# A change to a kernel

A Trainium2 kernel in Tile for eight cores. Each change is traced through the code before it is run; then its result is given, and at the end why.

## The inputs

From the reference program:

~~~python
kernel_name = 'mk_perceiver_d1_seqx_r4_5c6122'
~~~

The reference program's inputs, by name, type and shape, before any split over the cores:

~~~text
x: bfloat16 [8, 64, 256]
ctx_1024: bfloat16 [8, 1601, 256]
L0_xattn_Wq: bfloat16 [256, 256]
L0_xattn_bq: bfloat16 [256]
L0_xattn_Wk: bfloat16 [256, 256]
L0_xattn_bk: bfloat16 [256]
L0_xattn_Wv: bfloat16 [256, 256]
L0_xattn_bv: bfloat16 [256]
L0_xattn_Wo: bfloat16 [256, 256]
L0_xattn_bo: bfloat16 [256]
L0_attn_key: bfloat16 [4, 512, 256]
L0_attn_value: bfloat16 [4, 512, 256]
L0_attn_in_proj_weight: bfloat16 [768, 256]
L0_attn_out_proj_weight: bfloat16 [256, 256]
L0_ffn_Wg: bfloat16 [256, 8]
L0_ffn_bg: bfloat16 [8]
L0_ffn_W1: bfloat16 [8, 256, 1024]
L0_ffn_b1: bfloat16 [8, 1024]
L0_ffn_W2: bfloat16 [8, 1024, 256]
L0_ffn_b2: bfloat16 [8, 256]
~~~

## The kernel

This version passes the check below.

~~~python
from concourse import mybir
from concourse.libnrt import PhysicalAddress, get_dma_mask_from_physical, logical_to_physical_core_id
BF = mybir.dt.bfloat16
F32 = mybir.dt.float32
ACT = mybir.ActivationFunctionType
ALU = mybir.AluOpType
AX = mybir.AxisListType
NCH = 13
GROUPS = ([0], [1, 2, 3], [4], [5, 6], [7], [8], [9, 10], [11, 12])
VGROUPS = ([0, 1], [2, 3], [4, 5], [6, 7], [8, 9], [10, 11], [12])
def input_shard_spec():
    b = (("core_a", "core_b", "hbm"), None, None)
    return {"x": b, "ctx_1024": b}
def kernel(tc, ins, outs):
    nc = tc.nc
    out = outs[0]
    with (
        tc.sbuf_pool(name="const", bufs=1) as cp,
        tc.sbuf_pool(name="big", bufs=1) as bp,
        tc.sbuf_pool(name="work", bufs=3) as wp,
        tc.psum_pool(name="ps_s", bufs=4) as ps_s,
        tc.psum_pool(name="ps_a", bufs=1) as ps_a,
        tc.psum_pool(name="ps_m", bufs=3) as ps_m,
    ):
        body(tc, nc, ins, out, cp, bp, wp, ps_s, ps_a, ps_m)
def kp_of(ch):
    return 128 if ch < 12 else 65
def body(tc, nc, ins, out, cp, bp, wp, ps_s, ps_a, ps_m):
    V, S, P, T, D = nc.vector, nc.scalar, nc.gpsimd, nc.tensor, nc.sync
    order = tc.manual_schedule(engines={T.engine, V.engine, S.engine, P.engine})
    order.__enter__()
    wz = cp.tile([128, 128], BF, name="wz")
    V.memset(wz[:], 0.0)
    bqk = cp.tile([128, 2, 256], BF, name="bqk")
    V.memset(bqk[:], 0.0)
    ident = cp.tile([128, 128], BF, name="ident")
    V.memset(ident[:], 0.0)
    ones = cp.tile([128, 128], BF, name="ones")
    V.memset(ones[:], 1.0)
    bmask = cp.tile([128, 8, 64], BF, name="bmask")
    V.memset(bmask[:], 0.25)
    eps = cp.tile([128, 1], F32, name="eps")
    V.memset(eps[:], 1e-5)
    va, va_t = {}, {}
    for sub in VGROUPS:
        t = bp.tile([128, 2, 16, 17], BF, name=f"va{sub[0]}")
        V.memset(t[:, :, :, 16:17], 1.0)
        va_t[sub[0]] = t
        for i, ch in enumerate(sub):
            va[ch] = t[:, i]
    b2 = cp.tile([128, 256], BF, name="b2")
    V.memset(b2[:], 0.0)
    b1 = cp.tile([128, 8, 128], BF, name="b1")
    V.memset(b1[:], 0.0)
    def load_t(name, ap):
        t = bp.tile([128, 2, ap.shape[0]], BF, name=name)
        D.dma_start_transpose(out=t[:], in_=ap)
        return t
    x_sb = bp.tile([64, 256], BF, name="x_sb")
    D.dma_start(out=x_sb[:], in_=ins["x"][0])
    wk = bp.tile([128, 2, 256], BF, name="wk")
    S.dma_start(out=wk[:], in_=ins["L0_xattn_Wk"].rearrange("(c p) i -> p c i", p=128))
    wq = bp.tile([128, 2, 256], BF, name="wq")
    P.dma_start(out=wq[:], in_=ins["L0_xattn_Wq"].rearrange("(c p) i -> p c i", p=128))
    P.affine_select(out=ident[:], in_=ident[:], compare_op=ALU.not_equal, fill=1.0, base=0,
                    pattern=[[-1, 128]], channel_multiplier=1)
    P.dma_start(out=bqk[0:1, 0].rearrange("o (j a d) -> o j a d", a=2, d=16), in_=ins["L0_xattn_bq"].rearrange("(o a j d) -> o j a d", o=1, a=2, d=16))
    P.dma_start(out=bqk[0:1, 1].rearrange("o (j a d) -> o j a d", a=2, d=16), in_=ins["L0_xattn_bk"].rearrange("(o a j d) -> o j a d", o=1, a=2, d=16))
    bv = cp.tile([128, 256], BF, name="bv")
    P.dma_start(out=bv[:], in_=ins["L0_xattn_bv"].rearrange("(o d) -> o d", o=1).to_broadcast([128, 256]))
    S.preload_act_table_set("natural_log_exp_and_others")
    cin = ins["ctx_1024"][0]
    ctxT = {}
    lateT = {}
    ctxT[0] = load_t("ctxT0", cin[0:512])
    wvT = load_t("wvT", ins["L0_xattn_Wv"][:, :])
    ctxT[4] = load_t("ctxT4", cin[512:1024])
    ctxT[8] = bp.tile([128, 2, 592], BF, name="ctxT8")
    D.dma_start_transpose(out=ctxT[8][:, :, 0:576], in_=cin[1024:1600])
    with nc.allow_non_contiguous_dma(reason="the last key, transposed"):
        D.dma_start(out=ctxT[8][:, :, 576:577], in_=cin[1600:1601].rearrange("o (k p) -> p k o", p=128))
    w1, w2 = [], []
    def load_expert(e):
        a = bp.tile([128, 2, 1024], BF, name=f"w1_{e}")
        D.dma_start(out=a[:], in_=ins["L0_ffn_W1"][e].rearrange("(k p) h -> p k h", p=128))
        w1.append(a)
        a = bp.tile([128, 8, 256], BF, name=f"w2_{e}")
        D.dma_start(out=a[:], in_=ins["L0_ffn_W2"][e].rearrange("(j p) d -> p j d", p=128))
        w2.append(a)
    lateT["woT"] = load_t("woT", ins["L0_xattn_Wo"][:, :])
    load_expert(0)
    wiT = load_t("wiT", ins["L0_attn_in_proj_weight"][:, :])
    load_expert(1)
    lateT["wo2T"] = load_t("wo2T", ins["L0_attn_out_proj_weight"][:, :])
    for e in range(2, 8):
        load_expert(e)
    P.affine_select(out=bmask[:], in_=bmask[:], compare_op=ALU.is_ge, fill=0.0, base=0,
                    pattern=[[-16, 8], [0, 64]], channel_multiplier=1)
    P.affine_select(out=bmask[:], in_=bmask[:], compare_op=ALU.is_ge, fill=0.0, base=15,
                    pattern=[[16, 8], [0, 64]], channel_multiplier=-1)
    state = {"first": True, "safe": False}
    chk = cp.tile([128, 2, 8], F32, name="chk")
    def bank(dtype=F32, cols=512):
        return ps_m.tile([128, cols], dtype, tag="m", name="mbank")
    def copy(eng, o, i):
        if eng is S:
            S.activation(o, i, ACT.Copy)
        else:
            eng.tensor_copy(o, i)
    def transpose_w(src, name, eng):
        dst = bp.tile([128, 2, 256], BF, name=name)
        ps = bank(BF, 512)
        pv = ps[:].rearrange("p (k c o) -> p k c o", k=2, c=2)
        for k in range(2):
            for c in range(2):
                T.transpose(pv[:, k, c], src[:, c, k * 128:(k + 1) * 128], ident[:])
        for k in range(2):
            copy(eng, dst[:, k].rearrange("p (j a d) -> p a j d", a=2, d=16), ps[:, k * 256:(k + 1) * 256].rearrange("p (a j d) -> p a j d", a=2, d=16))
        return dst
    def warm(n, dst=None):
        if state["safe"]:
            return
        if dst is None:
            ps = bank(F32, 128)
            for _ in range(n):
                T.matmul(ps[:], wz[:], wz[:], start=True, stop=True)
        else:
            for _ in range(n):
                T.matmul(dst[:, 0:128], wz[:], wz[:], start=False, stop=False, skip_group_check=True)
    def stats(xin):
        st = wp.tile([64, 6], F32, tag="st", name="st")
        V.bn_stats(st[:], xin)
        mv = wp.tile([64, 2], F32, tag="mv", name="mv")
        V.bn_aggr(mv[:], st[:])
        lv = wp.tile([64, 1], F32, tag="lv", name="lv")
        S.activation(lv[:], mv[:, 1:2], ACT.Ln, bias=eps[0:64])
        rs = wp.tile([64, 1], F32, tag="rs", name="rs")
        S.activation(rs[:], lv[:], ACT.Exp, scale=-0.5)
        xc = wp.tile([64, 256], BF, tag="xc", name="xc")
        V.tensor_scalar(xc[:], xin, mv[:, 0:1], None, op0=ALU.subtract)
        dg = wp.tile([64, 64], BF, tag="dg", name="dg")
        V.tensor_scalar(dg[:], ident[0:64, 0:64], rs[:], None, op0=ALU.mult)
        return xc, dg
    def xpose(xc_dg, name, dup=False, dst=None):
        xc, dg = xc_dg
        ps = bank(F32, 128)
        pv = ps[:].rearrange("p (k t) -> p k t", k=2)
        for k in range(2):
            T.matmul(pv[:, k], xc[:, k * 128:(k + 1) * 128], dg[:], start=True, stop=True)
        xT = bp.tile([128, 2, 64], BF, name=name)[:] if dst is None else dst
        V.tensor_copy(xT, pv)
        if not dup:
            return xT
        xd = bp.tile([128, 2, 2, 64], BF, name=name + "d")
        S.activation(xd[:], pv.unsqueeze(2).to_broadcast([128, 2, 2, 64]), ACT.Copy)
        return xT, xd
    def attend_out(a, which, wT, X, before):
        V.reciprocal(chk[:, which], a[:, :, 0, 16])
        for i in range(2):
            rows = slice(64 * i, 64 * i + 64)
            V.tensor_tensor(oz[i][rows], a[rows, :, i, 0:16], chk[rows, which].unsqueeze(2).to_broadcast([64, 8, 16]), op=ALU.mult)
        before()
        for i in range(2):
            ps = bank(F32, 64)
            T.matmul(ps[:], oz[i][:].rearrange("p j d -> p (j d)"), i2[:, 0:64], start=True, stop=True)
            copy((S, V)[i], oT[i][:, 0:64], ps[:])
        if X is None:
            X = ps_a.tile([128, 512], F32, tag="acc", name="X")
            T.matmul(X[:, 256:512], i2[:], xbo[:], start=True, stop=False, skip_group_check=True)
        for i in range(2):
            T.matmul(X[:, 256:512], oT[i][:], wT[:, i], start=False, stop=False, skip_group_check=True)
        return X
    KT, KTg = {}, {}
    def keysT(ch, k, n):
        g = min(ch // 4 * 4, 8)
        return ctxT[g][:, k, (ch - g) * 128:(ch - g) * 128 + n]
    acc = ps_a.tile([128, 8, 2, 17], F32, tag="acc", name="acc")
    def next_s():
        return ps_s.tile([128, 512], F32, tag="s", name="s")
    bkf = cp.tile([128, 2], F32, name="bkf")
    def note(chs, c, t):
        KTg[chs[0], c] = t
        for i, ch in enumerate(chs):
            KT[ch, c] = t[:, 128 * i:128 * i + kp_of(ch)]
    def g_keys2(chs):
        n = sum(kp_of(ch) for ch in chs)
        ps = bank(F32, 2 * n)
        pv = ps[:].rearrange("p (c n) -> p c n", c=2)
        for c in range(2):
            for k in range(2):
                T.matmul(pv[:, c], wkT[:, k, c * 128:(c + 1) * 128], keysT(chs[0], k, n), start=(k == 0), stop=(k == 1))
        t = bp.tile([128, 2, n], BF, name=f"KT{chs[0]}")
        V.tensor_tensor(t[:], pv, bkf[:].unsqueeze(2).to_broadcast([128, 2, n]), op=ALU.add)
        for c in range(2):
            note(chs, c, t[:, c])
    def g_keys(chs, c, eng, ps=None, wait=False):
        n = sum(kp_of(c) for c in chs)
        ps = bank() if ps is None else ps
        for k in range(2):
            T.matmul(ps[:, 0:n], wkT[:, k, c * 128:(c + 1) * 128], keysT(chs[0], k, n), start=(k == 0), stop=(k == 1))
        t = bp.tile([128, n], BF, name=f"KT{chs[0]}_{c}")
        note(chs, c, t[:])
        def evacuate():
            if eng is S:
                S.activation(t[:], ps[:, 0:n], ACT.Identity, bias=bkf[:, c:c + 1])
            else:
                V.tensor_tensor(t[:], ps[:, 0:n], bkf[:, c:c + 1].to_broadcast([128, n]), op=ALU.add)
        if wait:
            return evacuate
        evacuate()
    def g_values(sub):
        kp = kp_of(sub[0])
        m = len(sub)
        ps = bank()
        pv = ps[:].rearrange("p (j h d) -> p j h d", j=2, d=16)
        for j, ch in enumerate(sub):
            for k in range(2):
                T.matmul(ps[0:kp, j * 256:(j + 1) * 256], keysT(ch, k, kp), wvT[:, k], start=(k == 0), stop=(k == 1))
        dst = va_t[sub[0]][0:kp, 0:m, :, 0:16]
        V.tensor_tensor(dst, pv[0:kp, 0:m],
                        bv[0:kp].rearrange("p (h d) -> p h d", d=16).unsqueeze(1).to_broadcast([kp, m, 16, 16]), op=ALU.add)
    def score(ch, c, dm=None):
        kp = kp_of(ch)
        ps = next_s()
        T.matmul(ps[0:kp], KT[ch, c], qblk[c][:].rearrange("p h q -> p (h q)"), start=True, stop=(dm is None))
        if dm is not None:
            T.matmul(ps[0:kp], ones[:, 0:kp], dm[:].rearrange("p g q -> p (g q)"), start=False, stop=True)
        pt = wp.tile([128, 512], BF, tag="pt", bufs=12, name="pt")
        S.activation(pt[0:kp], ps[0:kp], ACT.Exp)
        return pt
    def score_pair(ch):
        kp = kp_of(ch)
        ps = [next_s() for _ in range(2)]
        for c in range(2):
            for i in range(2):
                rows = slice(64 * i, 64 * i + 64)
                T.matmul(ps[i][0:kp, 256 * c:256 * c + 256], KT[ch, c][rows],
                         qblk[c][rows, 4 * i:4 * i + 4].rearrange("p h q -> p (h q)"), start=True, stop=True)
        pts = []
        for i in range(2):
            pt = wp.tile([128, 512], BF, tag="pt", bufs=12, name="pt")
            S.activation(pt[0:kp], ps[i][0:kp], ACT.Exp)
            pts.append(pt)
        return pts
    def pv_pair(acc, ch, pts):
        kp = kp_of(ch)
        for i in range(2):
            for c in range(2):
                for pp in range(2):
                    g = 4 * c + 2 * i + pp
                    T.matmul(acc[:, g].rearrange("p i e -> p (i e)"), pts[i][0:kp, 256 * c + 128 * pp:256 * c + 128 * pp + 128],
                             va[ch][0:kp].rearrange("p (i j) e -> p j i e", i=2)[:, g],
                             start=False, stop=(ch == 12), skip_group_check=True)
    def pv_acc(acc, ch, c, pt):
        kp = kp_of(ch)
        for pp in range(4):
            g = c * 4 + pp
            T.matmul(acc[:, g].rearrange("p i e -> p (i e)"), pt[0:kp, pp * 128:(pp + 1) * 128],
                     va[ch][0:kp].rearrange("p (i j) e -> p j i e", i=2)[:, g],
                     start=state["first"], stop=(ch == 12), skip_group_check=True)
            state["first"] = False
    G = GROUPS
    warm(25)
    xn1 = stats(x_sb[:])
    wkT = transpose_w(wk, "wkT", V)
    wqT = transpose_w(wq, "wqT", S)
    xn1T = xpose(xn1, "xn1T")
    evac = [g_keys(G[0], c, (S, V)[c], next_s(), True) for c in range(2)]
    psb = bank(F32, 2)
    for c in range(2):
        T.matmul(psb[:, c:c + 1], bqk[:, 1, c * 128:(c + 1) * 128], ones[:, 0:1], start=True, stop=True)
    S.activation(bkf[:], psb[:], ACT.Copy)
    psq = bank(F32, 128)
    pqv = psq[:].rearrange("p (c t) -> p c t", c=2)
    for c in range(2):
        T.matmul(pqv[:, c], bqk[:, 0, c * 128:(c + 1) * 128], ones[:, 0:64], start=True, stop=False)
        for k in range(2):
            T.matmul(pqv[:, c], wqT[:, k, c * 128:(c + 1) * 128], xn1T[:, k], start=False, stop=(k == 1))
    qT = bp.tile([128, 2, 64], BF, name="qT")
    copy(S, qT[:], pqv)
    evac[0]()
    evac[1]()
    g_keys(G[1], 0, S, next_s())
    qblk = []
    for c in range(2):
        qb = bp.tile([128, 8, 64], BF, name=f"qblk{c}")
        V.tensor_tensor(qb[:], qT[:, c].unsqueeze(1).to_broadcast([128, 8, 64]), bmask[:], op=ALU.mult)
        qblk.append(qb)
    g_keys(G[1], 1, V, next_s())
    g_values([0, 1])
    xbo = bp.tile([128, 256], BF, name="xbo")
    P.dma_start(out=xbo[0:64], in_=ins["x"][0])
    P.dma_start(out=xbo[64:128], in_=ins["L0_xattn_bo"].rearrange("(o d) -> o d", o=1).to_broadcast([64, 256]))
    wg = cp.tile([128, 2, 8], BF, name="wg")
    P.dma_start(out=wg[:], in_=ins["L0_ffn_Wg"].rearrange("(c p) e -> p c e", p=128))
    bg = cp.tile([128, 8], BF, name="bg")
    P.memset(bg[:], 0.0)
    P.dma_start(out=bg[0:1], in_=ins["L0_ffn_bg"].rearrange("(o d) -> o d", o=1))
    P.dma_start(out=b1[0:8], in_=ins["L0_ffn_b1"].rearrange("e (j p) -> j e p", p=128))
    P.dma_start(out=b2[0:8], in_=ins["L0_ffn_b2"][:, :])
    pmask = cp.tile([128, 2, 64], BF, name="pmask")
    P.tensor_tensor(pmask[:], bmask[:, 0:2], bmask[:, 2:4], op=ALU.add)
    P.tensor_tensor(pmask[:], pmask[:], bmask[:, 4:6], op=ALU.add)
    P.tensor_tensor(pmask[:], pmask[:], bmask[:, 6:8], op=ALU.add)
    i2 = cp.tile([128, 128], BF, name="i2")
    P.memset(i2[:, 64:128], 0.0)
    P.tensor_tensor(i2[:, 0:64], ident[:, 0:64], ident[:, 64:128], op=ALU.add)
    wiT2 = bp.tile([128, 2, 2, 256], BF, name="wiT2")
    cmask = cp.tile([64, 2, 64], BF, name="cmask")
    P.memset(cmask[:], 0.0)
    P.affine_select(out=cmask[:], in_=cmask[:], compare_op=ALU.is_ge, fill=-1e30, base=0,
                    pattern=[[0, 2], [1, 64]], channel_multiplier=-1)
    blk8 = cp.tile([128, 8, 64], BF, name="blk8")
    P.memset(blk8[:], 0.0)
    P.affine_select(out=blk8[:], in_=blk8[:], compare_op=ALU.not_equal, fill=1.0, base=0,
                    pattern=[[-1, 8], [0, 64]], channel_multiplier=1)
    sel8 = cp.tile([128, 8, 128], BF, name="sel8")
    P.memset(sel8[:], 0.0)
    P.affine_select(out=sel8[:], in_=sel8[:], compare_op=ALU.not_equal, fill=1.0, base=0,
                    pattern=[[-1, 8], [0, 128]], channel_multiplier=1)
    oT, oz = [], []
    for i in range(2):
        oT.append(bp.tile([128, 128], BF, name=f"oT{i}"))
        P.memset(oT[i][:, 64:128], 0.0)
        oz.append(bp.tile([128, 8, 16], BF, name=f"oz{i}"))
        P.memset(oz[i][:], 0.0)
    hgs = []
    for i in range(8):
        hgs.append(bp.tile([128, 576], BF, name=f"hg{i}"))
        P.memset(hgs[i][:, 512:576], 0.0)
    yT = bp.tile([128, 192], BF, name="yT")
    P.memset(yT[:, 128:192], 0.0)
    xn3T = bp.tile([128, 192], BF, name="xn3T")
    P.memset(xn3T[:, 128:192], 0.0)
    gt = cp.tile([128, 128], BF, name="gt")
    P.memset(gt[:], 0.0)
    v2 = bp.tile([128, 2, 8, 17], BF, name="v2")
    P.memset(v2[:], 0.0)
    P.memset(v2[0:64, :, 0:4, 16:17], 1.0)
    P.memset(v2[64:128, :, 4:8, 16:17], 1.0)
    for i in range(2):
        for k in range(2):
            P.tensor_copy(wiT2[:, i, k].rearrange("p (j a d) -> p a j d", a=2, d=16),
                          wiT[:, k, 256 * i:256 * i + 256].rearrange("p (a j d) -> p a j d", a=2, d=16))
    pts = {}
    def K(*chs):
        return lambda: g_keys2(chs)
    def Vp(*sub):
        return lambda: g_values(sub)
    def PV(*chs):
        return lambda: [pv_pair(acc, ch, pts[ch]) for ch in chs]
    def PV0():
        for c, pt in first:
            pv_acc(acc, 0, c, pt)
    first = [(c, score(0, c)) for c in range(2)]
    g_values([2, 3])
    for batch, work in (
        ([1, 2], [K(4), K(5, 6), K(7), PV0]),
        ([3, 4], [Vp(4, 5), PV(1, 2)]),
        ([5, 6], [K(8), K(9, 10), PV(3, 4)]),
        ([7, 8], [Vp(6, 7), K(11, 12), PV(5)]),
        ([9, 10], [Vp(8, 9), Vp(10, 11)]),
        ([11, 12], [PV(6, 7, 8), Vp(12), PV(9, 10, 11, 12)]),
    ):
        for ch in batch:
            pts[ch] = score_pair(ch)
        for f in work:
            f()
    def masks():
        s2 = [next_s() for _ in range(4)]
        for c in range(2):
            for g in range(4):
                T.matmul(s2[g][64 * c:64 * c + 64, 0:128], ident[0:64, 0:64], cmask[:].rearrange("p h k -> p (h k)"),
                         start=True, stop=False, skip_group_check=True)
        return s2
    s2 = masks()
    X = attend_out(acc, 0, lateT["woT"], None, lambda: warm(7, s2[3][:, 256:384]))
    psc = bank(F32, 16)
    for e in range(6, 8):
        T.matmul(psc[:, 8 * e - 48:8 * e - 40], b1[:, e], ident[:, 0:8], start=True, stop=True)
    b1c = cp.tile([128, 2, 8], F32, name="b1c")
    S.activation(b1c[:].rearrange("p e j -> p (e j)"), psc[:], ACT.Copy)
    parts = (range(1, 4), range(4, 8))
    every = [bp.tile([64, len(part), 256], BF, name=f"every{part[0]}") for part in parts]
    for t in every:
        P.memset(t[:], 0.0)
    mine = bp.tile([64, 256], BF, name="mine")
    def rest(X, s2):
        warm(21, s2[3][:, 256:384])
        xn2T, xn2d = xpose(stats(X[0:64, 256:512]), "xn2T", True)
        warm(6, s2[3][:, 256:384])
        psq = bank(F32, 128)
        pq = psq[:].rearrange("p (c t) -> p c t", c=2)
        psk = bank(F32, 128)
        pk = psk[:].rearrange("p (c t) -> p c t", c=2)
        for i, o in enumerate((pq, pk)):
            for c in range(2):
                for k in range(2):
                    T.matmul(o[:, c], wiT2[:, i, k, c * 128:(c + 1) * 128], xn2T[:, k], start=(k == 0), stop=(k == 1))
        psv = bank(F32, 256)
        for k in range(2):
            T.matmul(psv[:], xn2d[:, k].rearrange("p i t -> p (i t)"), wiT[:, k, 512:768], start=(k == 0), stop=(k == 1))
        qb2 = wp.tile([128, 2, 2, 64], BF, name="qb2")
        V.tensor_tensor(qb2[:], pq.unsqueeze(2).to_broadcast([128, 2, 2, 64]), pmask[:].unsqueeze(1).to_broadcast([128, 2, 2, 64]), op=ALU.mult)
        kT2 = wp.tile([128, 2, 64], BF, name="kT2")
        S.activation(kT2[:], pk, ACT.Copy)
        if state["safe"]:
            nm = wp.tile([128, 8], F32, name="nm")
            for c in range(2):
                for g in range(4):
                    ps = bank(F32, 64)
                    T.matmul(ps[:], cmask[:].rearrange("p h q -> p (h q)"), ident[0:64, 0:64], start=True, stop=False)
                    T.matmul(ps[:], qb2[32 * g:32 * g + 32, c].rearrange("p a q -> p (a q)"), kT2[32 * g:32 * g + 32, c],
                             start=False, stop=True)
                    i = 4 * c + g
                    V.tensor_reduce(nm[:, i:i + 1], ps[:], axis=AX.X, op=ALU.max, negate=True)
                    dm = wp.tile([128, 128], BF, tag="dm2", name="dm2")
                    V.tensor_scalar(dm[:], ident[:], nm[:, i:i + 1], None, op0=ALU.mult)
                    T.matmul(s2[g][64 * c:64 * c + 64, 0:128], ones[:, 0:64], dm[:], start=False, stop=False, skip_group_check=True)
        for g in range(4):
            for c in range(2):
                T.matmul(s2[g][64 * c:64 * c + 64, 0:128], kT2[32 * g:32 * g + 32, c],
                         qb2[32 * g:32 * g + 32, c].rearrange("p a q -> p (a q)"), start=False, stop=True, skip_group_check=True)
        warm(6)
        pvv = psv[:].rearrange("p (a j d) -> p a j d", a=2, d=16)
        V.tensor_copy(v2[0:64, :, 0:4, 0:16], pvv[0:64, :, 0:4])
        V.tensor_copy(v2[64:128, :, 4:8, 0:16], pvv[64:128, :, 4:8])
        acc2 = bank(F32, 272)[:].rearrange("p (j a e) -> p j a e", a=2, e=17)
        for g in range(4):
            p2 = wp.tile([128, 128], BF, tag="p2", bufs=4, name="p2")
            S.activation(p2[:], s2[g][:, 0:128], ACT.Exp)
            for c in range(2):
                T.matmul(acc2[:, 4 * c + g].rearrange("p a e -> p (a e)"), p2[:], v2[:, :, 4 * c + g], start=True, stop=True)
        hbanks = {}
        def bias(e, ps):
            hbanks[e] = ps
            T.matmul(ps[:], b1[:, e], blk8[:].rearrange("p j t -> p (j t)"), start=True, stop=False, skip_group_check=True)
        def meanwhile():
            bias(0, next_s())
            bias(1, next_s())
            warm(3, hbanks[1])
        attend_out(acc2, 1, lateT["wo2T"], X, meanwhile)
        if not state["safe"]:
            good = wp.tile([128, 2, 2, 8], BF, name="good")
            P.tensor_scalar(good[:, 0], chk[:], 2.0 ** 60, None, op0=ALU.is_le)
            P.tensor_scalar(good[:, 1], chk[:], 2.0 ** -60, None, op0=ALU.is_ge)
            flag = cp.tile([1, 1], mybir.dt.int32, name="flag")
        bias(2, next_s())
        bias(3, next_s())
        bias(4, bank())
        bias(5, bank())
        if not state["safe"]:
            psf = bank(F32, 32)
            T.matmul(psf[:], ones[:], good[:].rearrange("p a b h -> p (a b h)"), start=True, stop=True)
        warm(6, hbanks[5])
        st3 = stats(X[0:64, 256:512])
        if not state["safe"]:
            mn = wp.tile([1, 1], F32, name="mn")
            V.tensor_reduce(mn[:], psf[0:1], axis=AX.X, op=ALU.min)
            V.tensor_scalar(flag[:], mn[:], 127.5, None, op0=ALU.is_lt)
        x3 = xpose(st3, "x3", dst=xn3T[:, 0:128].rearrange("p (k t) -> p k t", k=2))
        def up(e):
            biased = e in hbanks
            if not biased:
                hbanks[e] = next_s()
            ps = hbanks[e]
            for j in range(8):
                for k in range(2):
                    T.matmul(ps[:, j * 64:(j + 1) * 64], w1[e][:, k, j * 128:(j + 1) * 128], x3[:, k],
                             start=(not biased and k == 0), stop=(k == 1), skip_group_check=True)
        def gelu(e):
            h = wp.tile([128, 8, 64], BF, tag="h", bufs=4, name="h")
            S.activation(h[:].rearrange("p j t -> p (j t)"), hbanks[e][:], ACT.Gelu)
            hg = hgs[e]
            V.tensor_tensor(hg[:, 0:512].rearrange("p (j t) -> p j t", j=8), h[:], gb[:, e].unsqueeze(1).to_broadcast([128, 8, 64]), op=ALU.mult)
            return hg
        def late_bias(e):
            hb = wp.tile([128, 8, 64], F32, tag="hb", bufs=2, name="hb")
            V.tensor_tensor(hb[:], hbanks[e][:].rearrange("p (j t) -> p j t", j=8), b1c[:, e - 6].unsqueeze(2).to_broadcast([128, 8, 64]), op=ALU.add)
            hbanks[e] = hb[:].rearrange("p j t -> p (j t)")
        def down(e, hg, n=8):
            for j in range(n):
                for c in range(2):
                    T.matmul(yps[c], w2[e][:, j, c * 128:(c + 1) * 128], hg[:, j * 64:(j + 1) * 64],
                             start=False, stop=(e == 7 and j == n - 1), skip_group_check=True)
        warm(5, hbanks[5])
        psl = bank(F32, 8)
        T.matmul(psl[:], ones[:], bg[:], start=True, stop=False)
        for k in range(2):
            T.matmul(psl[:], xn3T[:, 64 * k:64 * k + 128], wg[:, k], start=False, stop=(k == 1))
        up(0)
        up(1)
        m8 = wp.tile([64, 8], F32, name="m8")
        V.max(m8[:], psl[0:64])
        nm1 = wp.tile([64, 1], F32, name="nm1")
        V.tensor_scalar(nm1[:], m8[:, 0:1], -1.0, None, op0=ALU.mult)
        ex = wp.tile([64, 8], F32, name="ex")
        sm = wp.tile([64, 1], F32, name="sm")
        S.activation(ex[:], psl[0:64], ACT.Exp, bias=nm1[:], accum_out=sm[:])
        sel = wp.tile([64, 8], F32, name="sel")
        V.tensor_scalar(sel[:], psl[0:64], m8[:, 1:2], None, op0=ALU.is_ge)
        V.reciprocal(sm[:], sm[:])
        V.scalar_tensor_tensor(gt[0:64, 0:8], ex[:], sm[:], sel[:], op0=ALU.mult, op1=ALU.mult)
        up(2)
        psgt = bank(F32, 64)
        T.matmul(psgt[:], gt[:], ident[:, 0:64], start=True, stop=True)
        gT = wp.tile([128, 64], BF, name="gT")
        V.tensor_copy(gT[:], psgt[:])
        up(3)
        psg = bank(F32, 512)
        for e in range(8):
            T.matmul(psg[:, e * 64:(e + 1) * 64], sel8[:, e], gT[:], start=True, stop=True)
        gb = wp.tile([128, 8, 64], BF, name="gb")
        psgv = psg[:].rearrange("p (e t) -> p e t", e=8)
        V.tensor_copy(gb[:, 0:2], psgv[:, 0:2])
        up(4)
        up(5)
        hg = {0: gelu(0), 1: gelu(1)}
        yb = next_s()
        yps = [yb[:, 0:64], yb[:, 64:128]]
        for c in range(2):
            T.matmul(yps[c], b2[:, c * 128:(c + 1) * 128], gT[:], start=(c == 0), stop=False, skip_group_check=True)
        V.tensor_copy(gb[:, 2:8], psgv[:, 2:8])
        down(0, hg[0])
        down(1, hg[1])
        for e in range(2, 5):
            hg[e] = gelu(e)
        up(6)
        late_bias(6)
        hg[5] = gelu(5)
        down(2, hg[2])
        up(7)
        late_bias(7)
        for e in range(6, 8):
            hg[e] = gelu(e)
        for e in range(3, 7):
            down(e, hg[e])
        hg = hg[7]
        down(7, hg, 5)
        V.tensor_copy(yT[:, 0:128], yb[:, 0:128])
        for j in range(5, 8):
            T.matmul(X[:, 256:512], hg[:, j * 64:j * 64 + 128], w2[7][:, j], start=False, stop=False, skip_group_check=True)
        for c in range(2):
            T.matmul(X[:, 256 + c * 128:384 + c * 128], yT[:, 64 * c:64 * c + 128], ident[:], start=False, stop=(c == 1), skip_group_check=True)
        if not state["safe"]:
            state["unsafe"] = nc.values_load(flag[:], min_val=0, max_val=1)
        V.tensor_copy(mine[:], X[0:64, 256:512])
    rest(X, s2)
    order.__exit__(None, None, None)
    def cross_safe():
        dms = []
        for c in range(2):
            mx = wp.tile([128, 4, len(GROUPS)], F32, tag="mx", name="mx")
            for gi, chs in enumerate(GROUPS):
                n = sum(kp_of(ch) for ch in chs)
                for pp in range(4):
                    ps = bank()
                    T.matmul(ps[:, 0:n], qblk[c][:, 2 * pp:2 * pp + 2].rearrange("p h q -> p (h q)"), KTg[chs[0], c], start=True, stop=True)
                    V.tensor_reduce(mx[:, pp, gi:gi + 1], ps[:, 0:n], axis=AX.X, op=ALU.max)
            nm = wp.tile([128, 4], F32, tag="nmx", name="nmx")
            V.tensor_reduce(nm[:], mx[:], axis=AX.X, op=ALU.max, negate=True)
            dm = bp.tile([128, 4, 128], BF, name=f"dm{c}")
            for pp in range(4):
                V.tensor_scalar(dm[:, pp], ident[:], nm[:, pp:pp + 1], None, op0=ALU.mult)
            dms.append(dm)
        acc = ps_a.tile([128, 8, 2, 17], F32, tag="acc", name="acc3")
        state["first"] = True
        for ch in range(NCH):
            for c in range(2):
                pv_acc(acc, ch, c, score(ch, c, dms[c]))
        return attend_out(acc, 0, lateT["woT"], None, lambda: None)
    state["safe"] = True
    with tc.If(state["unsafe"], preferred_fallthrough_block=False):
        rest(cross_safe(), masks())
    with tc.collective(replica_groups=[list(range(8))], shared_outs=[t[:] for t in every], sems=2) as cc:
        for arm in tc.SwitchCoreId([P.engine]):
            first = arm.logical - arm.logical % 8
            chip = [PhysicalAddress.from_phys(logical_to_physical_core_id(first + k, arm.node_id_4), node_id=arm.node_id_4) for k in range(8)]
            masks = [get_dma_mask_from_physical(pa.phys, chip[0].phys) for pa in chip]
            rank = arm.logical % 8
            if rank == 0:
                cc.wait_entry_barrier(synchronizes=[t[:] for t in every])
            for part, t, recv in zip(parts, every, cc.sems):
                if rank == 0:
                    cc.wait_inc(recv, sum(masks[k].bit_count() for k in part), acquire=[t[:]])
                elif rank in part:
                    cc.remote_dma(t[:, rank - part[0]], mine[:], remote_sem=recv, pid=chip[0].pnc, routing_id=chip[0].rid, dma_engine_mask=masks[rank])
    D.dma_start(out=out[0], in_=mine[:])
    for part, t, eng in zip(parts, every, (P, D)):
        eng.dma_start(out=out[part[0]:part[-1] + 1].rearrange("r p f -> p r f"), in_=t[:])
~~~

## The check

Each version is built for the chip and then run in the instruction-level simulator with its race detector on. The run must end, and the outputs must be finite and agree with the reference within bounds. A version can fail by a data race, a semaphore race, a deadlock, NaN or inf, wrong values, a read of memory that it has not written, or a refusal by the build. The simulator fills memory that was never written with NaN and refuses most reads of bytes that still belong to an earlier tile. Tile gives a tile its slot at its first write; tiles of one tag take their slots in the order in which the code first writes them, while other ready work may be reordered; a deadlock over slots is found when the kernel is built. The race detector takes semaphore waits and drains, with what follows from them, as order. Queue order serves between TensorE's matmuls and transposes, except in the row-tile case below; on another engine it does not order a compute instruction's write after an earlier compute instruction's read, whatever the distance. It also counts as data races, when nothing orders them, two engines on one PSUM bank and 32-partition quadrant, reads included; two matmuls from different row tiles of one tiling mode into one bank and quadrant; and two Pool instructions in which different Q7 cores both read or both write the same 16 partitions, the cores being counted from each operand's start partition. A wait on an engine's compute instruction covers its earlier compute instructions. Most reads of SBUF or PSUM bytes last written under another tensor's name are refused, padding included.

## Change 1, to the kernel above

~~~diff
--- before.py
+++ after.py
@@ -18,14 +18,12 @@
         tc.sbuf_pool(name="const", bufs=1) as cp,
         tc.sbuf_pool(name="big", bufs=1) as bp,
         tc.sbuf_pool(name="work", bufs=3) as wp,
-        tc.psum_pool(name="ps_s", bufs=4) as ps_s,
-        tc.psum_pool(name="ps_a", bufs=1) as ps_a,
-        tc.psum_pool(name="ps_m", bufs=3) as ps_m,
+        tc.psum_pool(name="ps", bufs=1) as psum,
     ):
-        body(tc, nc, ins, out, cp, bp, wp, ps_s, ps_a, ps_m)
+        body(tc, nc, ins, out, cp, bp, wp, psum)
 def kp_of(ch):
     return 128 if ch < 12 else 65
-def body(tc, nc, ins, out, cp, bp, wp, ps_s, ps_a, ps_m):
+def body(tc, nc, ins, out, cp, bp, wp, psum):
     V, S, P, T, D = nc.vector, nc.scalar, nc.gpsimd, nc.tensor, nc.sync
     order = tc.manual_schedule(engines={T.engine, V.engine, S.engine, P.engine})
     order.__enter__()
@@ -98,10 +96,13 @@
                     pattern=[[-16, 8], [0, 64]], channel_multiplier=1)
     P.affine_select(out=bmask[:], in_=bmask[:], compare_op=ALU.is_ge, fill=0.0, base=15,
                     pattern=[[16, 8], [0, 64]], channel_multiplier=-1)
+    rings = {"s": ["s0", "s1", "s2", "s3"], "m": ["m0", "m1", "m2"]}
     state = {"first": True, "safe": False}
     chk = cp.tile([128, 2, 8], F32, name="chk")
     def bank(dtype=F32, cols=512):
-        return ps_m.tile([128, cols], dtype, tag="m", name="mbank")
+        tag = rings["m"].pop(0)
+        rings["m"].append(tag)
+        return psum.tile([128, cols], dtype, tag=tag, name="mbank")
     def copy(eng, o, i):
         if eng is S:
             S.activation(o, i, ACT.Copy)
@@ -165,7 +166,7 @@
             T.matmul(ps[:], oz[i][:].rearrange("p j d -> p (j d)"), i2[:, 0:64], start=True, stop=True)
             copy((S, V)[i], oT[i][:, 0:64], ps[:])
         if X is None:
-            X = ps_a.tile([128, 512], F32, tag="acc", name="X")
+            X = psum.tile([128, 512], F32, tag="acc", name="X")
             T.matmul(X[:, 256:512], i2[:], xbo[:], start=True, stop=False, skip_group_check=True)
         for i in range(2):
             T.matmul(X[:, 256:512], oT[i][:], wT[:, i], start=False, stop=False, skip_group_check=True)
@@ -174,9 +175,11 @@
     def keysT(ch, k, n):
         g = min(ch // 4 * 4, 8)
         return ctxT[g][:, k, (ch - g) * 128:(ch - g) * 128 + n]
-    acc = ps_a.tile([128, 8, 2, 17], F32, tag="acc", name="acc")
+    acc = psum.tile([128, 8, 2, 17], F32, tag="acc", name="acc")
     def next_s():
-        return ps_s.tile([128, 512], F32, tag="s", name="s")
+        tag = rings["s"].pop(0)
+        rings["s"].append(tag)
+        return psum.tile([128, 512], F32, tag=tag, name="s")
     bkf = cp.tile([128, 2], F32, name="bkf")
     def note(chs, c, t):
         KTg[chs[0], c] = t
@@ -352,20 +355,24 @@
     def PV0():
         for c, pt in first:
             pv_acc(acc, 0, c, pt)
+    rings["s"].insert(0, "m2")
+    rings["m"].remove("m2")
     first = [(c, score(0, c)) for c in range(2)]
     g_values([2, 3])
     for batch, work in (
         ([1, 2], [K(4), K(5, 6), K(7), PV0]),
-        ([3, 4], [Vp(4, 5), PV(1, 2)]),
-        ([5, 6], [K(8), K(9, 10), PV(3, 4)]),
-        ([7, 8], [Vp(6, 7), K(11, 12), PV(5)]),
-        ([9, 10], [Vp(8, 9), Vp(10, 11)]),
+        ([3, 4], [Vp(4, 5), K(8), PV(1)]),
+        ([5, 6], [K(9, 10), PV(2, 3)]),
+        ([7, 8], [Vp(6, 7), K(11, 12), PV(4)]),
+        ([9, 10], [Vp(8, 9), Vp(10, 11), PV(5)]),
         ([11, 12], [PV(6, 7, 8), Vp(12), PV(9, 10, 11, 12)]),
     ):
         for ch in batch:
             pts[ch] = score_pair(ch)
         for f in work:
             f()
+    rings["s"].remove("m2")
+    rings["m"].append("m2")
     def masks():
         s2 = [next_s() for _ in range(4)]
         for c in range(2):
@@ -563,7 +570,7 @@
             for pp in range(4):
                 V.tensor_scalar(dm[:, pp], ident[:], nm[:, pp:pp + 1], None, op0=ALU.mult)
             dms.append(dm)
-        acc = ps_a.tile([128, 8, 2, 17], F32, tag="acc", name="acc3")
+        acc = psum.tile([128, 8, 2, 17], F32, tag="acc", name="acc3")
         state["first"] = True
         for ch in range(NCH):
             for c in range(2):
~~~

### Trace

**Step 1. Hunks.**
- Pools: `ps_s` (4), `ps_a` (1), `ps_m` (3) become one pool `ps` with `bufs=1`, and the signature of `body` follows.
- `rings` appears. `bank()` pops the head of `rings["m"]`, re-appends it and uses it as the tag.
- `X`, `acc` and `acc3` move to `psum`, tag `acc`.
- `next_s()` does the same as `bank()` over `rings["s"]`.
- Score loop: `m2` is lent to the s ring before it and returned after it; `K` and `PV` work is moved between batches.

**Step 2. Is there space?** The tags are s0 to s3, m0 to m2 and acc: eight tags of one slot each. Every tile is at most one 2 KiB bank: `g_keys2` has 2n of at most 512 fp32, `acc` 272. The total is eight banks, which the Trainium skill (PSUM) gives as the whole memory. It fits exactly.

**Step 3. What changes in slot choice?** Before, a new `mbank` tile could take whichever of three slots had been released. Now call n and call n+3 on a three-entry ring have the same tag with one slot. The second tile's first write must wait for the last accessor of the first, even if the other two banks are free. The question for every call is whether the tile three calls earlier is finished by instructions that stand earlier.

**Step 4. Calls before the loop.** The `bank()` calls run: `warm(25)` m0, wk m1, wq m2, `xpose` m0, `psb` m1, `psq` m2, `g_values([0, 1])` m0. Each reused tile's reader stands before the reuse: for example `copy(eng, dst...)` of wk precedes `psb` on m1. The s calls are two held for `evac` (s0, s1), then `g_keys(G[1], 0...)` s2 and `g_keys(G[1], 1...)` s3. No tag is reused before `evac[0]()` and `evac[1]()`. The m ring stands at [m1, m2, m0] and the s ring at [s0, s1, s2, s3].

**Step 5. The loan.** `insert(0, "m2")` gives [m2, s0, s1, s2, s3]; `remove("m2")` leaves [m1, m0]. The first `score(0, 0)` takes m2, whose last tile was `psq`, read by `copy(S, qT[:], pqv)`, which `qblk` and so the score itself already need. Scores then rotate over five banks, each read by its own Exp on ScalarE. Those Exps depend on earlier scores on TensorE, apart from the `pt` slots.

**Step 6. Can `pt` slots (12) block?** Live counts: 2 from `first`, plus 4 is 6, `PV0` leaves 4; [3,4] gives 8, `PV(1)` leaves 6; [5,6] gives 10, `PV(2, 3)` leaves 6; [7,8] gives 10, `PV(4)` leaves 8; [9,10] gives 12, `PV(5)` leaves 10; [11,12] asks for 14. The Exps of channel 12 therefore wait for `PV(6...)`. TensorE reaches that PV after `score_pair(12)`, whose two banks belong to scores five calls earlier (channels 9 and 10), whose Exps do fit. PV 6 uses pts long written, so TensorE does not wait on the blocked Exp. This closes.

**Step 7. Moved work: are operands written first?** `K(8)` in batch [3,4] precedes scores of 8 in [7,8]. `K(9, 10)` in [5,6] precedes [9,10]. `K(11, 12)` in [7,8] precedes [11,12]. `PV(2, 3)` uses va2, written by `g_values([2, 3])`; `PV(4)` and `PV(5)` use `Vp(4, 5)`. `PV0` still comes first with `state["first"]`, so one start flag clears the acc bank. Accumulation order 1, 2, 3, ... is kept.

**Step 8. m calls in the loop.** `g_values([2, 3])` m1, K4 m0, K56 m1, K7 m0, V45 m1, K8 m0, K9/10 m1, V67 m0, K11/12 m1, V89 m0, V10/11 m1, V12 m0. Each is evacuated by VectorE within its own function, so a ring of two serves. After the return the m ring is [m1, m0, m2].

**Step 9. After the loop, up to `acc2`.** `attend_out` takes m1 and m0, `psc` m2, `xpose` for xn2T m1, `psq` m0, `psk` m2, `psv` m1, `warm(6)` m0, `acc2` m2. `warm` on m0 follows `qb2`, which reads `psq`. `acc2` on m2 follows `kT2`, which reads `psk`. The second `attend_out` takes m1 (after both `v2` copies of `psv`) and m0 (after `warm`). These close by the reads standing earlier.

**Step 10. The held banks.** Next come `bias(4, bank())` on m2 and `bias(5, bank())` on m1. m2's earlier tile `acc2` was read by `oz`, so both get slots. They stay live: `up(4)`, `up(5)` write them and `gelu(4)`, `gelu(5)` read them far below. `psf = bank(F32, 32)` takes m0. `warm(6, hbanks[5])` asks for no tile. Then `x3 = xpose(st3, ...)` calls `bank(F32, 128)`: the ring head is m2, the tag of `hbanks[4]`.

The first write in that `xpose` is `T.matmul(pv[:, k], xc[...], dg[:], start=True, stop=True)`. It needs m2's slot, so it waits for the release of `hbanks[4]`, whose accessors include `up(4)` on TensorE and `gelu(4)` on ScalarE. Both stand later in the code.

Could `up(4)` overtake? `order = tc.manual_schedule(engines={T.engine, ...})` keeps TensorE in code order here. Without that order there is still a data cycle: `up(4)` reads `x3[:, k]`, which `V.tensor_copy(xT, pv)` fills from the very tile that waits. So the cycle is xpose tile, release of `hbanks[4]`, `up(4)`, `x3`, xpose tile. Nothing breaks it.

With the old pool of three, `xpose` could use `psf`'s slot once `mn` was read, while `hbanks[4]` and `hbanks[5]` kept theirs.

**Step 11. The remaining places.** In the safe pass `psf` is absent; `xpose` gets the third tag and `psl` gets that of `hbanks[4]`. There `gelu(4)` writes the fifth `h` tile of a tag of four slots, and a slot is freed only by a multiply by `gb`, derived from `psl`, so it locks too. On the s ring, `yb` reuses the bank of bias 0, read by `gelu(0)` earlier; `up(6)` follows `gelu(1)` and `up(7)` follows `gelu(2)`. These close.

**Step 12. Weighing.** The one fault is the slot cycle on m2 at `x3`. It holds on every schedule and is met while the kernel is built, before any race or value could be judged. The forecast is a deadlock over slots reported by the build.

Verdict before the run: it deadlocks (chance of passing: 3 in 100).

### Result

The version deadlocked.

~~~text
concourse.bass_interp.DeadlockException: Deadlock detected!
Tile mbank_877 (needed by I-878, InstMatmult from kernel.py::150) is waiting for a slot of tag 'm2' of pool 'ps' (bufs=1); all of that tag's slots are held by mbank_850.
If the tiles on a line above must be live at the same time, raise bufs= for their tag or give some of them another tag.
Core 0, ins I-879, InstMatmult from kernel.py::150 deadlocked waiting for instruction I-878, InstMatmult from kernel.py::150 to start in instruction I-879
Core 0, ins I-880, InstTensorCopy from kernel.py::152 deadlocked waiting for instruction I-879, InstMatmult from kernel.py::150 to complete in instruction I-880
Core 0, ins I-880, InstTensorCopy from kernel.py::152 deadlocked waiting for instruction I-878, InstMatmult from kernel.py::150 to complete in instruction I-880
Core 0, ins I-881, InstMatmult from kernel.py::130 deadlocked waiting for instruction I-879, InstMatmult from kernel.py::150 to start in instruction I-881
Core 0, ins I-882, InstMatmult from kernel.py::130 deadlocked waiting for instruction I-881, InstMatmult from kernel.py::130 to start in instruction I-882
Core 0, ins I-883, InstMatmult from kernel.py::130 deadlocked waiting for instruction I-882, InstMatmult from kernel.py::130 to start in instruction I-883
Core 0, ins I-887, InstMatmult from kernel.py::495 deadlocked waiting for instruction I-885, InstMatmult from kernel.py::130 to start in instruction I-887
Core 0, ins I-888, InstMatmult from kernel.py::497 deadlocked waiting for instruction I-880, InstTensorCopy from concourse/ker
~~~

## Trying a fix

Step 10 found it: I-878 and `mbank_877` are the first matmul and tile of `x3`'s `xpose`, `mbank_850` is `hbanks[4]`, tag `m2`. One repair is to keep held tags out of rotation. In the safe pass, `psv` across the eight `nm` banks is the same slip.

~~~diff
--- before.py
+++ after.py
@@ -406,4 +406,5 @@
                     T.matmul(o[:, c], wiT2[:, i, k, c * 128:(c + 1) * 128], xn2T[:, k], start=(k == 0), stop=(k == 1))
         psv = bank(F32, 256)
+        psv_tag = rings["m"].pop()
         for k in range(2):
             T.matmul(psv[:], xn2d[:, k].rearrange("p i t -> p (i t)"), wiT[:, k, 512:768], start=(k == 0), stop=(k == 1))
@@ -433,4 +434,5 @@
         V.tensor_copy(v2[0:64, :, 0:4, 0:16], pvv[0:64, :, 0:4])
         V.tensor_copy(v2[64:128, :, 4:8, 0:16], pvv[64:128, :, 4:8])
+        rings["m"].append(psv_tag)
         acc2 = bank(F32, 272)[:].rearrange("p (j a e) -> p j a e", a=2, e=17)
         for g in range(4):
@@ -457,4 +459,5 @@
         bias(4, bank())
         bias(5, bank())
+        held = [rings["m"].pop() for _ in range(2)]
         if not state["safe"]:
             psf = bank(F32, 32)
@@ -553,4 +556,5 @@
             state["unsafe"] = nc.values_load(flag[:], min_val=0, max_val=1)
         V.tensor_copy(mine[:], X[0:64, 256:512])
+        rings["m"].extend(held)
     rest(X, s2)
     order.__exit__(None, None, None)
~~~

With two tags withdrawn, `psf`, `x3`'s bank, `psl`, `psgt` and `psg` share the third, each read before the next is written. During `psv` the `nm` banks alternate over two. In the first pass `hbanks[4]` gets m2 and `hbanks[5]` m0, whose earlier readers stand above. Both tags return before the safe pass, and eight banks remain. The risk is a fault in the loop or the safe pass that the build error hid; none appears in the recount. Chance of passing: 88 in 100.

The patched version passed the check.

The pass confirms that withdrawing the tags of `hbanks[4]` and `hbanks[5]` cures the deadlock; the patched version was not run on a chip. "is the same slip" is false of `psv`: its `v2` copies need no `nm` bank, and the safe pass stands after `order.__exit__`, so they may overtake. The `psv_tag` hunks, untested alone, spare the `nm` banks a wait for those copies and in return rotate them over two tags in place of three.

## Why change 1 failed

A tile takes its slot at its first write, and tiles of one tag share `bufs` slots; the rule is Tile's, and the message shows it. So a tile must not need a slot whose holder is released only through that tile. In the passing kernel `ps_m` had three interchangeable slots, and `psf`'s slot was free after `mn` was read.

On a chip. The build stops while the instructions are being ordered, so no program exists and nothing reaches a chip.

The trace in hindsight. Step 10 decided it, with the right cycle and tag. Step 4 is false in "No tag is reused before `evac[0]()` and `evac[1]()`": `xpose` reuses m0, `psb` m1 and `psq` m2 before them; only the s tags are not reused. The conclusion stands, since the held tiles lie on s0 and s1. The second lock, in the safe pass at `psl` (step 11), follows from the code, and that pass of the failing version was not run. Step 12 is false in "The one fault", and step 11 missed a lock of the first pass: `psl`, the call after `xpose`, gets m1 there, the tag of `hbanks[5]`, whose `up(5)` stands behind `psl` on TensorE, kept in code order there. The patched version lacks these locks: in each pass `xpose` and `psl` share the one tag left in the ring, by recount m1 in both. Steps 5 to 8 are borne out for the score loop, which the patch leaves as it was.

To carry over. When a PSUM pool of several slots becomes a fixed rotation of one-slot tags, walk the rotation over each stretch in which a tile stays live. Check that no new tile takes a live tile's tag while the live tile's last accessor depends on the new one, for example through data, through another tag's slots or through an engine order that is held fixed.
